# A change to a kernel

A Trainium2 kernel in raw Bass. Each change is traced through the code before it is run; then its result is given, and at the end why.

## The inputs

From the reference program:

~~~python
kernel_name = 'mk_decoder_postln_d1_seqx_r2_14f615'
~~~

The reference program's inputs, by name, type and shape:

~~~text
x: float32 [16, 512, 512]
ctx_1024: float32 [16, 512, 512]
L0_attn_Wqkv: float32 [1536, 512]
L0_attn_bqkv: float32 [1536]
L0_attn_Wproj: float32 [512, 512]
L0_attn_bproj: float32 [512]
L0_attn_scale: float32 []
L0_xattn_wqg: float32 [512]
L0_xattn_bqg: float32 [512]
L0_xattn_wkg: float32 [512]
L0_xattn_bkg: float32 [512]
L0_xattn_wvg: float32 [512]
L0_xattn_bvg: float32 [512]
L0_xattn_wql: float32 [512]
L0_xattn_bql: float32 [512]
L0_xattn_wkl: float32 [512]
L0_xattn_bkl: float32 [512]
L0_xattn_wvl: float32 [512]
L0_xattn_bvl: float32 [512]
L0_xattn_wp: float32 [512]
L0_xattn_bp: float32 [512]
L0_ffn_Wr: float32 [512, 8]
L0_ffn_br: float32 [8]
L0_ffn_W1: float32 [8, 512, 2048]
L0_ffn_b1: float32 [8, 2048]
L0_ffn_W2: float32 [8, 2048, 512]
L0_ffn_b2: float32 [8, 512]
~~~

## The kernel

This version passes the check below. Parts that the changes do not touch are left out, as marked.

~~~python
import numpy as np
import concourse.bass as bass
from concourse import mybir
from contextlib import ExitStack
F32 = mybir.dt.float32
F32R = mybir.dt.float32r
U32 = mybir.dt.uint32
ALU = mybir.AluOpType
ACT = mybir.ActivationFunctionType
AX = mybir.AxisListType
P = 128
NB = 16
T = 512
C = 512
CC = C // P
TT = T // P
HD = 32
NH = C // HD
XH = 4
DFF = 2048
FC = DFF // P
NE = 8
SEG = P // TT
SUM = 32
EPS_DEN = 0.001
EPS_LN = 1e-05
XSCALE = float(C) ** -0.5
HALVES = 2 * FC
JOBS = 3 * CC
NQ = 3
NR = 2
NW = 4
NX = 3
EARLY = 6
LAST = FC - 4
def upto(batch, per, n):
    due = min(batch * per + n, NB * per)
    return due if due > 0 else None
def inside(b):
    return 0 <= b < NB
def plan(usual, *first):
    return np.array(list(first) + [usual] * (NB - len(first)))
def at(i, h, slot):
    return next((b for b in range(max(i - 3, 0), min(i + 2, NB)) if slot[b] == HALVES * (i - b) + h), None)
def step(i, h):
    for b in range(max(i - 3, 0), min(i + 2, NB)):
        n = HALVES * (i - b) + h - int(FFN[b])
        if 0 <= n < HALVES and n % 2 == 0:
            return FC * b + n // 2
    return None
JOB = [plan(*p) for p in ((0, 0, -12, -13), (1, 1, -11, -11), (2, 2, -5, -11), (4, 4, -3, -9), (5, 6, -1, -8), (6, 7, 0, -6), (10, 11, 2, 6), (11, 12, 4, 7), (12, 13, 4, 8), (14, 15, 5, 8), (15, 16, 8, 11), (16, 17, 9, 12))]
SPLIT_1 = plan(-1, 16)
LOAD_X = plan(17)
LOAD_CTXT = plan(18)
LOAD_XT = plan(20, 20, -2)
LOAD_CTX = plan(25, 23, 23)
DEN = plan(19, 17, 18)
RALL = plan(20, 18)
SPREAD = plan(21, 20)
HIGH = plan(22, 20, 21)
LOW = plan(23, 21)
PROJECT = plan(25, 23, 25, 26)
CTX_SUM = plan(26, 24, 26, 27)
SPLIT_X = plan(29, 27, 6, 30)
NORM_1 = plan(31, 30, 31, 32)
GRAM = plan(33)
SCORES = plan(34, 33)
CTX_ROW = plan(35, 33)
X_SUM = plan(36, 34)
EXPS = plan(39, 36)
WEIGH = plan(40, 37, 41)
TURN = plan(43, 41, 44)
CONST = plan(44, 43, 45)
ATTEND = plan(45, 43, 46)
NORM_2 = plan(51, 51, 52)
MEAN = plan(54, 53, 55)
ROUTE = plan(56, 54, 57)
CHOOSE = plan(57, 57, 56)
FFN = plan(64, 62)
def build(nc, d, out):
    wq_dram = nc.dram_tensor("wq_scratch", [JOBS, P, 2 * CC * P], F32, kind="Internal").ap()
    with ExitStack() as ctx:
        def sb(name, shape, dt=F32):
            return ctx.enter_context(nc.sbuf_tensor(name, shape, dt))
        def sem(name):
            return ctx.enter_context(nc.semaphore(name))
# ... lines 87 to 89 left out
        we_hi, we_lo = sb("we_hi", [P, NW, 2 * C], F32R), sb("we_lo", [P, NW, 2 * C], F32R)
# ... lines 91 to 93 left out
        xT_hi, xT_lo = sb("xT_hi", [P, CC, T], F32R), sb("xT_lo", [P, CC, T], F32R)
# ... lines 95 to 99 left out
        X = [sb(f"x{n}", [P, TT, C]) for n in range(NX)]
# ... lines 101 to 106 left out
        WKG, BKG, WKL, BKL, WVG, BVG, WVL, BVL = range(8)
# ... lines 108 to 117 left out
        WQG, BQG, WQL, BQL, WP, BP = range(6)
# ... lines 119 to 123 left out
        nbq, wp2 = sb("nbq", [P, 2, XH]), sb("wp2", [P, XH])
        c_col = sb("c_col", [P, XH])
        parts = sb("parts", [P, 2, XH])
        s_x, s_q = sb("s_x", [P, XH]), sb("s_q", [P, 2, XH])
        neg_max, neg_scaled, e_sum, e_rec, e_rec2, k_const = (
            sb(n, [P, 2, XH]) for n in ("neg_max", "neg_scaled", "e_sum", "e_rec", "e_rec2", "k_const"))
        k_all, k_all2 = sb("k_all", [P, XH]), sb("k_all2", [P, XH])
        by_expert, part_logits = sb("by_expert", [P, P]), sb("part_logits", [P, 1])
        logits, top, found = sb("logits", [1, NE]), sb("top", [1, NE]), sb("found", [1, NE], U32)
        idx = sb("idx", [1, NB], U32)
        b1 = sb("b1", [P, 2, FC])
        stats, mv = sb("stats", [P, 3, TT, 6]), sb("mv", [P, 3, TT, 2])
        var_e, rstd, neg_m, shift = (sb(n, [P, 3, TT]) for n in ("var_e", "rstd", "neg_m", "shift"))
        M0, M1, M2, H_PS = (ctx.enter_context(nc.psum_tensor(n, [P, 512], F32)) for n in ("m0", "m1", "m2", "h_ps"))
        acc = [ctx.enter_context(nc.psum_tensor(f"acc{t}", [P, C], F32)) for t in range(TT)]
        AB = [M0, M1]
        den_ps = M0[:, 0:P]
        by_head = M2[:, :].rearrange("p (h e) -> p h e", h=XH)
        col_ps = M2[:, 0:XH * SUM].rearrange("p (h e) -> p h e", h=XH)
        mean_ps, route_ps = M2[:, 0:P], M2[0:1, 0:NE]
        TR_BANK = [M2, M0, M1, M2]
        made, masks_done, preset, heads_mm = sem("made"), sem("masks_done"), sem("preset"), sem("heads_mm")
        small_in, consts_in = sem("small_in"), sem("consts_in")
        rq_in = [sem(f"rq_in{j}") for j in range(JOBS)]
        wp_in, wphi_done, wplo_done = sem("wp_in"), sem("wphi_done"), sem("wplo_done")
# ... lines 149 to 162 left out
        mv_done = [sem(f"mv{n}_done") for n in range(3)]
        ve_done = [sem(f"ve{n}_done") for n in range(3)]
        rstd_done = [sem(f"rstd{n}_done") for n in range(3)]
        nm_done = [sem(f"nm{n}_done") for n in range(3)]
        shift_done = [sem(f"shift{n}_done") for n in range(3)]
# ... lines 168 to 175 left out
        aT_mm, kb_mm, aT_done, kb_done, x1c_done = (sem(n) for n in ("aT_mm", "kb_mm", "aT_done", "kb_done", "x1c_done"))
        out_mm, res2_done = sem("out_mm"), sem("res2_done")
        xsum_done, x2sum_done = sem("xsum_done"), sem("x2sum_done")
        mean_mm, part_done, route_mm, logit_done, top_done, found_done, idx_done = (
            sem(n) for n in ("mean_mm", "part_done", "route_mm", "logit_done", "top_done", "found_done", "idx_done"))
        tr_mm, x2hi_done, x2lo_done = sem("tr_mm"), sem("x2hi_done"), sem("x2lo_done")
        we_in = [sem(f"we_in{s}") for s in range(NR)]
        b1_in = [sem("b1_in0"), sem("b1_in1")]
        whi_done, wlo_done = sem("whi_done"), sem("wlo_done")
        up_mm, h_done, hhi_done, hlo_done, down_mm, acc_mm = (
            sem(n) for n in ("up_mm", "h_done", "hhi_done", "hlo_done", "down_mm", "acc_mm"))
        b2_done, res3_done, stored = [sem("b2_done0"), sem("b2_done1")], sem("res3_done"), sem("stored")
        JOB_MM = (k_mm, v_mm, q_mm)
        x1_rest = a_v[:, :, :, :].rearrange("p v h e -> p v (h e)")
        def bank(a, j):
            return (acc if a == 1 or a == 2 and j < EARLY else AB)[j % 2]
        def out_bank(c, t):
            return (acc[2], acc[3], H_PS, M2)[t] if c == 0 else M2
        def row_bank(c):
            return H_PS[:, :].rearrange("p (h e) -> p h e", h=XH) if c == 0 else by_head
        def numer(a):
            return X[NX - 1] if a == 1 else y
        def qk(a):
            return raw[:, :, :].rearrange("p r (s n) -> p (r s) n", s=2) if a == 1 else xT_raw
        def y_hi(a):
            return x2T_hi if a == 1 else xT_hi
        def y_lo(a):
            return x2T_lo if a == 1 else xT_lo
        def context(c):
            return X[NX - 1] if c == 1 else ctx_tok
        def staged(j):
            return (raw_q, X[1], ctx_T)[j // 4][:, j % 4, :]
        def held(j):
            if j < NQ:
                return wq[:, j, :, :, :].rearrange("p s t n -> p (s t n)")
            if j < NQ + 2 * NW:
                return (we_hi, we_lo)[(j - NQ) // NW][:, (j - NQ) % NW, :]
            return h_hi[:, :, :].rearrange("p t n -> p (t n)")
        def up_bank(b, f):
            return (H_PS, M0, M1, M2)[f - LAST] if b == NB - 1 and f >= LAST else H_PS
        def h_part(usual, last, b, f):
            return last[:, f - LAST, :] if b == NB - 1 and f >= LAST else usual[:, f % 2, :]
        block = ctx.enter_context(nc.Block())
        MADE = 11
# ... lines 220 to 222 left out
        def _(sp):
            def load_raw(j):
                sp.dma_start(staged(j), d["w_qkv"][j]).then_inc(rq_in[j], 16)
            def store_job(j):
                sp.wait_ge(wqhi_done, j + 1)
                sp.wait_ge(wqlo_done, j + 1)
                sp.dma_start(wq_dram[j], held(j).bitcast(F32)).then_inc(wq_st[j % NQ], 16)
            def load_job(a, j):
                if (due := upto(a, CC, j // 3) if j >= NQ else upto(a - 1, CC, CC)) is not None:
                    sp.wait_ge(JOB_MM[j % NQ], due)
                if a == 2:
                    sp.wait_ge(wq_st[j % NQ], 16 * CC)
                sp.dma_start(wq[:, j % NQ, :, :, :].rearrange("p s t n -> p (s t n)").bitcast(F32), wq_dram[j]).then_inc(wq_in[j % NQ], 16)
# ... lines 236 to 245 left out
            sp.dma_start(x1_rest, d["xT"][1, :, 2:4, :]).then_inc(xT1_in, 16)
            sp.dma_start(X[NX - 1][:, :, :].rearrange("p t n -> p (t n)"), d["w_proj"]).then_inc(wp_in, 16)
            sp.dma_start(X[0][:, :, :], d["x_tok"][0]).then_inc(xtok_in, 16)
            sp.dma_start(rows[:, :, :], d["rows"].broadcast_to([P, 8, C])).then_inc(consts_in, 16)
            sp.dma_start(wr[:, :], d["wr"]).then_inc(consts_in, 16)
            sp.dma_start(br[:, :], d["br"]).then_inc(consts_in, 16)
            for i in range(NB + 3):
                for h in range(HALVES):
# ... lines 254 to 256 left out
                                store_job(j)
                            if a > 1 and j + NQ < JOBS:
                                load_job(a, j + NQ)
                            if a > 0 and inside(a + 1) and j + NQ >= JOBS:
                                load_job(a + 1, j + NQ - JOBS)
                    if (z := at(i, h, FFN + 45)) is not None:
                        if z < NB - 1:
                            sp.wait_ge(norm_done, TT * z + TT)
                            sp.dma_start(out[z], X[z % NX][:, :, :]).then_inc(stored, 16)
                        else:
                            for t in range(TT):
                                sp.wait_ge(norm_done, TT * z + t + 1)
                                sp.dma_start(out[z, :, t, :], X[z % NX][:, t, :]).then_inc(stored, 16)
                    if (a := at(i, h, LOAD_X)) is not None and a > 0:
                        if (due := upto(a - NX, 16, 16)) is not None:
                            sp.wait_ge(stored, due)
                        if a == 1:
                            sp.wait_ge(wqlo_done, JOBS)
                        if a == NX - 1:
                            sp.wait_ge(g_mm, 2)
                        sp.dma_start(X[a % NX][:, :, :], d["x_tok"][a]).then_inc(xtok_in, 16)
                    if (a := at(i, h, LOAD_XT)) is not None and a > 0 and inside(a + 1):
                        sp.wait_ge(den_mm, a + 1 if a > 1 else 1)
                        sp.dma_start(xT_raw[:, :, :], d["xT"][a + 1]).then_inc(xT_in, 16)
                    if (a := at(i, h, LOAD_CTX)) is not None:
# ... lines 282 to 293 left out
                        sp.wait_ge(idx_done, c + 1)
                        expert = sp.value_load(idx[0:1, c:c + 1], min_val=0, max_val=NE - 1)
                        if (due := upto(c - 2, FC, FC)) is not None:
                            sp.wait_ge(h_done, due)
                        sp.dma_start(b1[:, c % 2, :], d["b1"][bass.ds(expert, 1)].rearrange("a p f -> p (a f)")).then_inc(b1_in[c % 2], 16)
                    if (g := step(i, h + 5)) is not None:
                        if g >= NR:
                            sp.wait_ge(wlo_done, g - NR + 1)
                        else:
                            sp.wait_ge(den_mm, 2)
                        sp.dma_start(raw[:, g % NR, :],
                                     d["w12"][bass.ds(expert, 1), g % FC].rearrange("a p n -> p (a n)")).then_inc(we_in[g % NR], 16)
            sp.wait_ge(stored, 16 * (NB - 1 + TT))
        @block.gpsimd
        def _(pool):
            for m, value in ((ident, 0.0), (ones, 1.0), (half, -0.5), (low_set, -1.0)):
                pool.memset(m[:, :], value).then_inc(made, 1)
            pool.memset(head_sum[:, :, :], 1.0).then_inc(made, 1)
            pool.memset(zeros, 0.0).then_inc(made, 1)
            twice = head_sum[:, :, :].rearrange("p t (r h) -> p t r h", r=2)
            masks = [(ident[:, :], ALU.not_equal, 1.0, 0, [[-1, P]], 1),
                     (twice, ALU.is_ge, 0.0, 0, [[P, CC], [0, 2], [-HD, NH]], 1),
                     (twice, ALU.is_ge, 0.0, HD - 1, [[-P, CC], [0, 2], [HD, NH]], -1),
                     (low_set[:, :], ALU.is_ge, 0.0, -NH, [[-SEG, TT]], 1),
                     (low_set[:, :], ALU.is_ge, 0.0, SEG - 1, [[SEG, TT]], -1)]
# ... lines 319 to 324 left out
            def rstd_of(n, b):
                pool.wait_ge(ve_done[n], b + 1)
                if (due := upto(b - 1, TT, TT)) is not None:
                    pool.wait_ge((x1_done, x2_done, norm_done)[n], due)
                pool.tensor_tensor(rstd[:, n, :], var_e[:, n, :], half[:, :], ALU.pow).then_inc(rstd_done[n], 1)
                pool.wait_ge(rstd_done[n], b + 1)
                pool.wait_ge(nm_done[n], b + 1)
                pool.tensor_tensor(shift[:, n, :], neg_m[:, n, :], rstd[:, n, :], ALU.mult).then_inc(shift_done[n], 1)
            def rstd_of_tile(t):
                z, one = NB - 1, slice(t, t + 1)
                pool.wait_ge(ve_done[2], z + t + 1)
                pool.tensor_tensor(rstd[:, 2, one], var_e[:, 2, one], half[:, one], ALU.pow).then_inc(rstd_done[2], 1)
                pool.wait_ge(rstd_done[2], z + t + 1)
                pool.wait_ge(nm_done[2], z + t + 1)
                pool.tensor_tensor(shift[:, 2, one], neg_m[:, 2, one], rstd[:, 2, one], ALU.mult).then_inc(shift_done[2], 1)
            def tile_sum(b, done):
                x = X[b % NX]
                pool.tensor_tensor(x_sum[:, :], x[:, 0, :], x[:, 1, :], ALU.add).then_inc(done, 1)
                for t in range(2, TT):
                    pool.wait_ge(done, (TT - 1) * (b - 1) + t - 1)
                    pool.tensor_tensor(x_sum[:, :], x_sum[:, :], x[:, t, :], ALU.add).then_inc(done, 1)
            def diagonal(col, n, done):
                pool.tensor_copy(parts[:, 0, :].bitcast(F32R), col[:, :]).then_inc(high_done, 1)
                pool.wait_ge(high_done, n + 1)
                pool.tensor_tensor(parts[:, 1, :], col[:, :], parts[:, 0, :], ALU.subtract).then_inc(low_done, 1)
                pool.wait_ge(low_done, n + 1)
                pool.tensor_tensor(diag[:, :, :, :].rearrange("p s h e -> p (s h) e"),
                                   ident[:, :].unsqueeze(1).broadcast_to([P, 2 * XH, P]),
                                   parts[:, :, :].rearrange("p s h -> p (s h)").unsqueeze(2).broadcast_to([P, 2 * XH, P]),
                                   ALU.mult).then_inc(done, 1)
            def mix(i, h):
                if (b := at(i, h, FFN)) is not None:
                    pool.wait_ge(idx_done, b + 1)
                    expert = pool.value_load(idx[0:1, b:b + 1], min_val=0, max_val=NE - 1)
                    pool.wait_ge(tr_mm, CC * b + CC)
                    pool.dma_start(X[b % NX][:, :, :], d["b2"][bass.ds(expert, 1), :].unsqueeze(1).broadcast_to([P, TT, C]),
                                   accum_op=ALU.add).then_inc(b2_done[b % 2], 16)
                if (a := at(i, h, NORM_1 + 1)) is not None:
                    pool.wait_ge(x1_done, TT * a + TT)
                    if (due := upto(a - 1, 1, 1)) is not None:
                        pool.wait_ge(mean_mm, due)
                    if a > 0:
                        tile_sum(a, xsum_done)
                if (c := at(i, h, WEIGH + 2)) is not None:
                    pool.wait_ge(kall2_done, c + 1)
                    pool.wait_ge(c_mm, c + 1)
                    pool.wait_ge(diag_done, c + 1)
                    diagonal(k_all2, 2 * c + 1, diag2_done)
                if (z := at(i, h, FFN + 43)) is not None:
                    if z < NB - 1:
                        rstd_of(2, z)
                    else:
                        for t in range(TT):
                            rstd_of_tile(t)
                if (c := at(i, h, CONST + 1)) is not None and c > 0:
                    pool.wait_ge(kb_done, c)
                    pool.wait_ge(g_mm, c + 1)
                    pool.wait_ge(xsum_done, (TT - 1) * c)
                    for t in range(TT):
                        pool.tensor_tensor(X[c % NX][:, t, :], X[c % NX][:, t, :], const_b[:, :], ALU.add).then_inc(x1c_done, 1)
                if (a := at(i, h, LOAD_X + 1)) is not None:
                    pool.wait_ge(xtok_in, 16 * a + 16)
                    pool.dma_start(X[a % NX][:, :, :], d["b_proj"].broadcast_to([P, TT, C]), accum_op=ALU.add).then_inc(xb_done, 16)
                if (c := at(i, h, NORM_2)) is not None:
                    rstd_of(1, c)
                    pool.wait_ge(x2_done, TT * c + TT)
                    pool.wait_ge(sx_mm, c + 1)
                    if c > 0:
                        tile_sum(c, x2sum_done)
                if (a := at(i, h, CTX_SUM + 1)) is not None:
                    pool.wait_ge(csum_done, XH * a + XH)
                    if (due := upto(a - 1, 1, 1)) is not None:
                        pool.wait_ge(kb_mm, due)
                    if (due := upto(a - 1, 1, 1)) is not None:
                        pool.wait_ge(diag2_done, due)
                    diagonal(c_col, 2 * a, diag_done)
                if (a := at(i, h, NORM_1)) is not None:
                    rstd_of(0, a)
# ... lines 403 to 406 left out
        def _(act):
            def split_job(j):
                act.wait_ge(rq_in[j], 16)
                act.activation(held(j)[:, 0:C], staged(j), ACT.Copy).then_inc(wqhi_done, 1)
            def feature(a, cc, n):
                mm, done, col = ((k_mm, ek_done, CC + cc), (q_mm, eq_done, cc))[n]
                act.wait_ge(mm, CC * a + cc + 1)
                if n == 0:
                    if (due := upto(a, CC, cc)) is not None:
                        act.wait_ge(q_done, due)
                else:
                    act.wait_ge(k_done, CC * a + cc + 1)
                ps = bank(a, 3 * cc + 2 * n)
                act.activation(e_f[:, :], ps[:, :], ACT.Exp, bias=sb_qkv[:, col:col + 1], scale=scale[:, 0:1]).then_inc(done, 1)
                act.activation(r_f[:, :], ps[:, :], ACT.Relu, bias=sb_qkv[:, col:col + 1], scale=scale[:, 0:1]).then_inc(done, 1)
            def split_x(a):
                act.wait_ge(xT_in, 16 * a - 16)
                if (due := upto(a - 1 if a > 2 else 0, TT, TT)) is not None:
                    act.wait_ge(proj_mm, due)
                for n in range(2):
                    act.activation(xT_hi[:, 2 * n:2 * n + 2, :], xT_raw[:, 2 * n:2 * n + 2, :], ACT.Copy).then_inc(xhi_done, 1)
            def normalise(n, b):
                x = X[b % NX]
                for t in range(TT if n == 2 or b > 0 else 2):
                    if n == 2 and b == NB - 1:
                        act.wait_ge(shift_done[n], b + t + 1)
                    elif t == 0:
                        act.wait_ge(shift_done[n], b + 1)
                    act.activation(x[:, t, :], x[:, t, :], ACT.Identity, bias=shift[:, n, t:t + 1],
                                   scale=rstd[:, n, t:t + 1]).then_inc((x1_done, x2_done, norm_done)[n], 1)
            def high_part(a, cc):
                act.wait_ge(y_done, CC * a + cc + 1)
                act.activation(y_hi(a)[:, cc, :], numer(a)[:, cc, :], ACT.Copy).then_inc(yhi_done, 1)
            def exps(c, v):
                act.wait_ge(nmax_done, 2 * c + v + 1)
                if (due := upto(c - 1, 4 * XH, 4 * XH)) is not None:
                    act.wait_ge(av_done, due)
                for h in range(XH):
                    act.activation(s_a[:, v, h, :], s_a[:, v, h, :], ACT.Exp, bias=neg_scaled[:, v, h:h + 1],
                                   scale=XSCALE, accum_out=e_sum[:, v, h:h + 1]).then_inc(exp_done, 1)
            def split_x2(b, j):
                act.wait_ge(tr_mm, CC * b + j + 1)
                if b == 0:
                    act.wait_ge(proj_mm, 2 * TT)
                if (due := upto(b - 1, FC, FC)) is not None:
                    act.wait_ge(up_mm, due)
                act.activation(x2T_hi[:, j, :], TR_BANK[j][:, :], ACT.Copy).then_inc(x2hi_done, 1)
            def split_w(g):
                act.wait_ge(we_in[g % NR], 16 * (g // NR) + 16)
                if g >= NW:
                    act.wait_ge(down_mm, g - NW + 1)
                elif g == 0:
                    act.wait_ge(q_mm, 2 * CC)
                    for n in range(NQ):
                        act.wait_ge(wq_st[n], 16 * CC)
                act.activation(we_hi[:, g % NW, :], raw[:, g % NR, :], ACT.Copy).then_inc(whi_done, 1)
            def hidden(b, f):
                n = FC * b + f
                act.wait_ge(up_mm, n + 1)
                if f == 0:
                    act.wait_ge(b1_in[b % 2], 16 * (b // 2) + 16)
                if n >= 2:
                    act.wait_ge(hlo_done, n - 1)
                act.activation(hid[:, f % 2, :], up_bank(b, f)[:, :], ACT.Relu, bias=b1[:, b % 2, f:f + 1]).then_inc(h_done, 1)
                act.wait_ge(h_done, n + 1)
                if b == NB - 1 and f >= LAST:
                    act.wait_ge(proj_mm, NB * TT)
                elif n >= 2:
                    act.wait_ge(down_mm, n - 1)
                act.activation(h_part(h_hi, xT_hi, b, f), hid[:, f % 2, :], ACT.Copy).then_inc(hhi_done, 1)
            def mix(i, h):
                if (b := at(i, h, FFN)) is not None:
# ... lines 479 to 571 left out
        def _(dve):
            def split_job(j):
                dve.wait_ge(wqhi_done, j + 1)
                dve.tensor_tensor(held(j)[:, C:], staged(j), held(j)[:, 0:C].bitcast(F32), ALU.subtract).then_inc(wqlo_done, 1)
            def split_x(a):
                for n in range(2):
                    ns = slice(2 * n, 2 * n + 2)
                    dve.wait_ge(xhi_done, 2 * a + n + 3)
                    if (due := upto(a - 1 if a > 2 else 0, TT, TT)) is not None:
                        dve.wait_ge(proj_mm, due)
                    dve.tensor_tensor(xT_lo[:, ns, :], xT_raw[:, ns, :], xT_hi[:, ns, :].bitcast(F32), ALU.subtract).then_inc(xlo_done, 1)
            def keys(a, cc):
                dve.wait_ge(ek_done, 2 * CC * a + 2 * cc + 2)
                if (due := upto(a, CC, cc)) is not None:
                    dve.wait_ge(qk_done, due)
                dve.scalar_tensor_tensor(k_sum[:, :], e_f[:, :], 1.0, r_f[:, :], ALU.min, ALU.add).then_inc(k_done, 1)
            def values(a, cc):
                dve.wait_ge(v_mm, CC * a + cc + 1)
                dve.wait_ge(k_done, CC * a + cc + 1)
                if (due := upto(a, CC, cc)) is not None:
                    dve.wait_ge(num_done, due)
                dve.scalar_tensor_tensor(kv_sum[:, :], bank(a, 3 * cc + 1)[:, :], b_qkv[:, 2 * CC + cc:2 * CC + cc + 1],
                                         k_sum[:, :], ALU.add, ALU.mult).then_inc(kv_done, 1)
                dve.wait_ge(kv_done, CC * a + cc + 1)
                dve.tensor_tensor_scan(k_sum[:, :], k_sum[:, :], k_sum[:, :], 0.0, ALU.add, ALU.bypass).then_inc(kc_done, 1)
                dve.tensor_tensor_scan(kv_sum[:, :], kv_sum[:, :], kv_sum[:, :], 0.0, ALU.add, ALU.bypass).then_inc(kvc_done, 1)
            def queries(a, cc):
                dve.wait_ge(eq_done, 2 * CC * a + 2 * cc + 2)
                if (due := upto(a, CC, cc)) is not None:
                    dve.wait_ge(num_done, due)
                dve.scalar_tensor_tensor(q[:, :], e_f[:, :], 1.0, r_f[:, :], ALU.min, ALU.add).then_inc(q_done, 1)
                dve.wait_ge(q_done, CC * a + cc + 1)
                dve.wait_ge(kc_done, CC * a + cc + 1)
                if a == 1:
                    dve.wait_ge(wqlo_done, NR * 2)
                else:
                    dve.wait_ge(xlo_done, 2 * a + 4)
                dve.tensor_tensor(qk(a)[:, cc, :], q[:, :], k_sum[:, :], ALU.mult).then_inc(qk_done, 1)
            def numerator(a, cc):
                dve.wait_ge(q_done, CC * a + cc + 1)
                dve.wait_ge(kvc_done, CC * a + cc + 1)
                if a == 1:
                    dve.wait_ge(wplo_done, 1)
                elif a > 1:
                    dve.wait_ge(g_mm, a if a > 2 else 1)
                dve.tensor_tensor(numer(a)[:, cc, :], q[:, :], kv_sum[:, :], ALU.mult).then_inc(num_done, 1)
            def denominator(a):
                dve.wait_ge(den_mm, a + 1)
                if (due := upto(a - 1, TT, TT)) is not None:
                    dve.wait_ge(rall_done, due)
                dve.tensor_scalar(den[:, :].bitcast(F32), den_ps, EPS_DEN, None, ALU.max).then_inc(den_max, 1)
                dve.wait_ge(den_max, a + 1)
                dve.reciprocal(rden[:, :], den[:, :].bitcast(F32)).then_inc(rden_done, 1)
                dve.wait_ge(rden_done, 3 * a + 1)
                dve.tensor_copy(den[:, :], rden[:, :]).then_inc(rden_done, 1)
                dve.wait_ge(rden_done, 3 * a + 2)
                dve.scalar_tensor_tensor(rden[:, :], den[:, :].bitcast(F32), low_rows[:, 0:1], rden[:, :],
                                         ALU.mult, ALU.add).then_inc(rden_done, 1)
            def times_reciprocal(a, cc):
                dve.wait_ge(rb_mm, CC * a + cc + 1)
                dve.wait_ge(num_done, CC * a + cc + 1)
                dve.tensor_tensor(numer(a)[:, cc, :], numer(a)[:, cc, :], AB[(cc + 1) % 2][:, :], ALU.mult).then_inc(y_done, 1)
            def low_part(a, cc):
                dve.wait_ge(yhi_done, CC * a + cc + 1)
                dve.tensor_tensor(y_lo(a)[:, cc, :], numer(a)[:, cc, :], y_hi(a)[:, cc, :].bitcast(F32), ALU.subtract).then_inc(ylo_done, 1)
            def statistics(n, b, t):
                done = (res1_done, res2_done, res3_done)[n]
                dve.wait_ge(done, TT * b + t + 1)
                if (due := upto(b - 1, TT, TT)) is not None:
                    dve.wait_ge(mv_done[n], due)
                dve.bn_stats(stats[:, n, t, :], X[b % NX][:, t, :]).then_inc(st_done[n], 1)
            def moments(n, b, tiles=range(TT)):
                for t in tiles:
                    dve.wait_ge(st_done[n], TT * b + t + 1)
                    if t == 0:
                        if (due := upto(b - 1, 1, 1)) is not None:
                            dve.wait_ge(shift_done[n], due)
                    dve.bn_aggr(mv[:, n, t, :], stats[:, n, t, :]).then_inc(mv_done[n], 1)
                some = slice(tiles[0], tiles[-1] + 1)
                dve.wait_ge(mv_done[n], TT * b + some.stop)
                dve.tensor_scalar(var_e[:, n, some], mv[:, n, some, 1], EPS_LN, None, ALU.add).then_inc(ve_done[n], 1)
                dve.tensor_scalar(neg_m[:, n, some], mv[:, n, some, 0], -1.0, None, ALU.mult).then_inc(nm_done[n], 1)
            def normalise_rest(n):
                dve.wait_ge(shift_done[n], 1)
                for t in range(2, TT):
                    dve.tensor_scalar(X[0][:, t, :], X[0][:, t, :], rstd[:, n, t:t + 1], shift[:, n, t:t + 1],
                                      ALU.mult, ALU.add).then_inc((x1_done, x2_done)[n], 1)
            def residual1(a, t):
                dve.wait_ge(proj_mm, TT * a + t + 1)
                dve.wait_ge(xb_done, 16 * a + 16)
                x = X[a % NX][:, t, :]
                dve.tensor_tensor(x, AB[(t + 1) % 2][:, :], x, ALU.add).then_inc(res1_done, 1)
            def residual2(c, t):
                dve.wait_ge(out_mm, TT * c + t + 1)
                if c > 0:
                    dve.wait_ge(x1c_done, TT * (c - 1) + t + 1)
                x = X[c % NX][:, t, :]
                dve.tensor_tensor(x, out_bank(c, t)[:, :], x, ALU.add).then_inc(res2_done, 1)
            def residual3(z, t):
                if t < TT - 1:
                    dve.wait_ge(acc_mm, (TT - 1) * z + t + 1)
                else:
                    dve.wait_ge(down_mm, FC * z + (FC if z < NB - 1 else LAST + 1))
                dve.wait_ge(b2_done[z % 2], 16 * (z // 2) + 16)
                x = X[z % NX][:, t, :]
                dve.tensor_tensor(x, acc[t][:, :], x, ALU.add).then_inc(res3_done, 1)
            def row(n):
                return rows[:, n, :].rearrange("p (h e) -> p h e", h=XH)
            def per_channel(col):
                return col.unsqueeze(2).broadcast_to([P, XH, P])
            def scores_inner(c):
                dve.wait_ge(g_mm, c + 1)
                if (due := upto(c - 1, 4 * XH, 4 * XH)) is not None:
                    dve.wait_ge(av_done, due)
                for v, wqv in enumerate((WQG, WQL)):
                    dve.tensor_tensor(s_a[:, v, :, :], by_head, per_channel(cols[:, wqv, :]), ALU.mult).then_inc(sc_done, 1)
            def scores_ctx(c):
                dve.wait_ge(cb_done, c + 1)
                for v, bq in enumerate((BQG, BQL)):
                    dve.tensor_tensor(a_v[:, v, :, :], c_sb[:, :, :], per_channel(cols[:, bq, :]), ALU.mult).then_inc(sc_done, 1)
                dve.wait_ge(sc_done, 12 * c + 4)
                for v in range(2):
                    dve.tensor_tensor(s_a[:, v, :, :], s_a[:, v, :, :], a_v[:, v, :, :], ALU.add).then_inc(sc_done, 1)
                for v, wk in enumerate((WKG, WKL)):
                    dve.wait_ge(sc_done, 12 * c + 5 + v)
                    dve.tensor_tensor(s_a[:, v, :, :], s_a[:, v, :, :], row(wk), ALU.mult).then_inc(sc_done, 1)
            def token_sums(c):
                dve.wait_ge(sx_done, c + 1)
                dve.tensor_tensor(s_q[:, 0, :], s_x[:, :], cols[:, WQG, :], ALU.mult).then_inc(sq_done, 1)
                dve.tensor_tensor(s_q[:, 1, :], s_x[:, :], cols[:, WQL, :], ALU.mult).then_inc(sq_done, 1)
                dve.wait_ge(sq_done, 3 * c + 2)
                dve.tensor_tensor(s_q[:, :, :], s_q[:, :, :], nbq[:, :, :], ALU.add).then_inc(sq_done, 1)
            def scores_bias(c):
                dve.wait_ge(sq_done, 3 * c + 3)
                dve.wait_ge(sc_done, 12 * c + 6)
                for v, bk in enumerate((BKG, BKL)):
                    dve.tensor_tensor(a_v[:, v, :, :], row(bk), per_channel(s_q[:, v, :]), ALU.mult).then_inc(sc_done, 1)
            def scores_max(c):
                for v in range(2):
                    dve.wait_ge(sc_done, 12 * c + 9 + v)
                    dve.tensor_tensor(s_a[:, v, :, :], s_a[:, v, :, :], a_v[:, v, :, :], ALU.add).then_inc(sc_done, 1)
                for v in range(2):
                    dve.wait_ge(sc_done, 12 * c + 11 + v)
                    dve.reduce_max(neg_max[:, v, :], s_a[:, v, :, :], AX.X).then_inc(max_done, 1)
                for v in range(2):
                    dve.wait_ge(max_done, 2 * c + v + 1)
                    dve.tensor_scalar(neg_scaled[:, v, :], neg_max[:, v, :], -XSCALE, None, ALU.mult).then_inc(nmax_done, 1)
            def weigh(c, v):
                dve.wait_ge(exp_done, 2 * XH * c + (v + 1) * XH)
                dve.reciprocal(e_rec[:, v, :], e_sum[:, v, :]).then_inc(rec_done, 1)
                dve.wait_ge(rec_done, 2 * c + v + 1)
                dve.tensor_tensor(e_rec2[:, v, :], e_rec[:, v, :], wp2[:, :], ALU.mult).then_inc(rec2_done, 1)
                dve.wait_ge(rec2_done, 2 * c + v + 1)
                if (due := upto(c - 1, 1, 1)) is not None:
# ... lines 726 to 747 left out
            def logit_parts(e):
                dve.wait_ge(mean_mm, e + 1)
                if (due := upto(e - 1, 1, 1)) is not None:
                    dve.wait_ge(part_done, due)
                    dve.wait_ge(route_mm, due)
                dve.scalar_tensor_tensor(by_expert[:, :], mean_ps, 1.0 / T, wr[:, :], ALU.mult, ALU.mult,
                                         accum_out=part_logits[:, 0:1]).then_inc(part_done, 1)
            def choose(e):
                dve.wait_ge(route_mm, e + 1)
                dve.tensor_tensor(logits[:, :], route_ps, br[:, :], ALU.add).then_inc(logit_done, 1)
                dve.wait_ge(logit_done, e + 1)
                dve.max(top[:, :], logits[:, :]).then_inc(top_done, 1)
                dve.wait_ge(top_done, e + 1)
                dve.max_index(found[:, :], top[:, :], logits[:, :]).then_inc(found_done, 1)
                dve.wait_ge(found_done, e + 1)
                dve.tensor_copy(idx[0:1, e:e + 1], found[:, 0:1]).then_inc(idx_done, 1)
            def split_x2(b, j):
                dve.wait_ge(x2hi_done, CC * b + j + 1)
                if (due := upto(b - 1, FC, FC)) is not None:
                    dve.wait_ge(up_mm, due)
                dve.tensor_tensor(x2T_lo[:, j, :], TR_BANK[j][:, :], x2T_hi[:, j, :].bitcast(F32), ALU.subtract).then_inc(x2lo_done, 1)
            def split_w(g):
                dve.wait_ge(whi_done, g + 1)
                if g >= NW:
                    dve.wait_ge(down_mm, g - NW + 1)
                dve.tensor_tensor(we_lo[:, g % NW, :], raw[:, g % NR, :], we_hi[:, g % NW, :].bitcast(F32), ALU.subtract).then_inc(wlo_done, 1)
            def hidden(b, f):
                n = FC * b + f
                dve.wait_ge(hhi_done, n + 1)
                if b == NB - 1 and f >= LAST:
                    dve.wait_ge(proj_mm, NB * TT)
                elif n >= 2:
                    dve.wait_ge(down_mm, n - 1)
                dve.tensor_tensor(h_part(h_lo, xT_lo, b, f), hid[:, f % 2, :], h_part(h_hi, xT_hi, b, f).bitcast(F32), ALU.subtract).then_inc(hlo_done, 1)
# ... lines 782 to 863 left out
            for t in range(CC):
                dve.wait_ge(xhi_done, t + 1)
                dve.tensor_tensor(xT_lo[:, t, :], xT_raw[:, t, :], xT_hi[:, t, :].bitcast(F32), ALU.subtract).then_inc(xlo_done, 1)
                if t != 2:
                    split_job(min(t, 2))
            dve.wait_ge(small_in, 16 * 3)
            dve.tensor_scalar(sb_qkv[:, :], b_qkv[:, :], scale[:, 0:1], None, ALU.mult).then_inc(preset, 1)
            dve.tensor_scalar(nbq[:, 0, :], cols[:, BQG, :], float(T), None, ALU.mult).then_inc(preset, 1)
            dve.tensor_scalar(nbq[:, 1, :], cols[:, BQL, :], float(T), None, ALU.mult).then_inc(preset, 1)
            dve.tensor_scalar(wp2[:, :], cols[:, WP, :], 2.0, None, ALU.mult).then_inc(preset, 1)
            dve.wait_ge(made, MADE)
            dve.reduce_sum(low_rows[:, :], low_set[:, :], AX.X).then_inc(preset, 1)
            dve.wait_ge(preset, 5)
            for i in range(NB + 3):
                for h in range(HALVES):
                    mix(i, h)
                    if (g := step(i, h + 2)) is not None and g < NB * FC - 1:
                        split_w(g)
                    if (g := step(i, h - 1)) is not None:
                        if g == NB * FC - FC + LAST + 1:
                            split_w(NB * FC - 1)
                        hidden(g // FC, g % FC)
                    if (z := at(i, h, FFN + 33)) is not None:
                        for t in range(TT):
                            residual3(z, t)
                            if z == NB - 1:
                                statistics(2, z, t)
                                moments(2, z, [t])
        @block.tensor
        def _(pe):
            def keep_busy(bank, n):
                for _ in range(n):
                    pe.matmul(bank[:, 0:P], ones[:, :], ones[:, :], start=True, stop=True)
            def qkv(a, cc, part):
                j = 3 * cc + part
                if a == 0:
                    pe.wait_ge(wqhi_done, j + 1)
                    pe.wait_ge(wqlo_done, j + 1)
                if a > 1:
                    pe.wait_ge(wq_in[j % NQ], 16 * (CC * (a - 2) + cc + 1))
                if part == 0 and cc > 0:
# ... lines 905 to 925 left out
            def denominator(a):
                pe.wait_ge(qk_done, CC * a + CC)
                pe.wait_ge(kv_done, CC * a + CC)
                if a == 1:
                    pe.wait_ge(res1_done, TT)
                for cc in range(CC):
                    for s in range(TT):
                        last = pe.matmul(M0[s * SEG:s * SEG + SEG, 0:P], head_sum[:, cc, :], qk(a)[:, cc, s * P:s * P + P],
                                         start=(cc == 0), stop=(cc == CC - 1))
                last.then_inc(den_mm, 1)
            def spread_reciprocal(a, cc):
                if cc == 0:
                    pe.wait_ge(rall_done, TT * a + TT)
                    pe.wait_ge(eq_done, 2 * CC * a + 2 * CC)
                if cc == 1:
                    pe.wait_ge(den_max, a + 1)
                if cc >= 2:
                    pe.wait_ge(y_done, CC * a + cc - 1)
                pe.matmul(AB[(cc + 1) % 2][:, :], head_all[:, cc, :], rden_all[:, :], start=True, stop=True).then_inc(rb_mm, 1)
# ... lines 945 to 960 left out
            def gram(c):
                pe.wait_ge(x1_done, TT * c + TT)
                pe.wait_ge(ctx_in, 16 * c + 16)
                if (due := upto(c - 1, TT, TT)) is not None:
                    pe.wait_ge(res2_done, due)
                if (due := upto(c - 1, CC, CC)) is not None:
                    pe.wait_ge(x2lo_done, due)
                for h in range(XH):
                    hs = slice(h * P, h * P + P)
                    for t in range(TT):
                        last = pe.matmul(by_head[:, h, :], X[c % NX][:, t, hs], context(c)[:, t, hs], start=(t == 0), stop=(t == TT - 1))
                last.then_inc(g_mm, 1)
            def ctx_sums(c):
                pe.wait_ge(diag_done, c + 1)
                if c > 0:
                    pe.wait_ge(sc_done, 12 * c + 2)
                pe.matmul(row_bank(c), ones_r[:, :], diag[:, 0, :, :], start=True, stop=False)
                pe.matmul(row_bank(c), ones_r[:, :], diag[:, 1, :, :], start=False, stop=True).then_inc(c_mm, 1)
# ... lines 979 to 993 left out
            def means(e):
                pe.wait_ge(res2_done, TT * e + TT)
                if e > 0:
                    pe.wait_ge(x2sum_done, (TT - 1) * e)
                for t in range(TT if e == 0 else 1):
                    if e == 0:
                        pe.wait_ge(x2_done, t + 1)
                    for j in range(CC):
                        js = slice(j * P, j * P + P)
                        last = pe.matmul(mean_ps[j * SEG:j * SEG + SEG, :], ones[:, 0:SEG], X[0][:, t, js] if e == 0 else x_sum[:, js],
                                         start=(t == 0), stop=(t == TT - 1 or e > 0))
                last.then_inc(mean_mm, 1)
            def route(e):
                if e == 0:
                    pe.wait_ge(experts_done, 1)
                pe.wait_ge(part_done, e + 1)
                pe.matmul(route_ps, part_logits[:, :], expert_sum[:, :], start=True, stop=True).then_inc(route_mm, 1)
            def attention_T(c):
                pe.wait_ge(asum_done, c + 1)
                pe.wait_ge(sx_done, c + 1)
                for h in range(XH):
                    last = pe.transpose(M2[:, h * P:h * P + P], a_v[:, 0, h, :], ident[:, :])
                last.then_inc(aT_mm, 1)
            def constants(c):
                pe.wait_ge(diag2_done, c + 1)
                pe.wait_ge(aT_done, c + 1)
                for t in range(TT if c == 0 else 1):
                    ps = out_bank(c, t)[:, :].rearrange("p (h e) -> p h e", h=XH)
                    pe.matmul(ps, ones_r[:, :], diag[:, 0, :, :], start=True, stop=False)
                    last = pe.matmul(ps, ones_r[:, :], diag[:, 1, :, :], start=False, stop=(c > 0))
                last.then_inc(kb_mm, 1)
# ... lines 1025 to 1037 left out
            def transpose_x2(b, j):
                if j == 0:
                    pe.wait_ge(x2_done, TT * b + TT)
                    pe.wait_ge(logit_done, b + 1)
                if j in (1, 2):
                    if (due := upto(b + 1, TT, TT + 1 - j)) is not None:
                        pe.wait_ge(res1_done, due)
                if j == 3:
                    pe.wait_ge(x2lo_done, CC * b + 1)
                for t in range(TT):
                    last = pe.transpose(TR_BANK[j][:, t * P:t * P + P], X[b % NX][:, t, j * P:j * P + P], ident[:, :])
                last.then_inc(tr_mm, 1)
# ... lines 1050 to 1066 left out
            def down(b, f):
# ... lines 1068 to 1070 left out
                for t in range(TT):
                    ts = slice(t * P, t * P + P)
                    if f == 0:
                        if (due := upto(b - 1, TT, t + 1)) is not None:
                            pe.wait_ge(res3_done, due)
                        if b == 0 and t == 0:
                            pe.wait_ge(kv_done, 2 * CC + EARLY // 3)
                        if b == 0 and t == 1:
                            pe.wait_ge(eq_done, 4 * CC + 2 * (EARLY // 3))
                    for n, (hx, wx) in enumerate(((h_hi, we_hi), (h_hi, we_lo), (h_lo, we_hi))):
                        last = pe.matmul(acc[t][:, :], hx[:, f % 2, ts], wx[:, g % NW, C:], start=(f == 0 and n == 0),
                                         stop=(f == FC - 1 and n == 2))
                    if f == FC - 1 and t < TT - 1:
                        last.then_inc(acc_mm, 1)
                last.then_inc(down_mm, 1)
            def down_last():
                b = NB - 1
                early = [(t, f) for t in range(2) for f in range(LAST, FC - 1)] + [(t, FC - 1) for t in range(2)]
                for t, f in early + [(t, f) for t in range(2, TT) for f in range(LAST, FC)]:
                    ts = slice(t * P, t * P + P)
                    g = FC * b + f
                    if t == 0:
                        pe.wait_ge(hhi_done, g + 1)
                        pe.wait_ge(hlo_done, g + 1)
                    for n, (hx, wx) in enumerate(((xT_hi, we_hi), (xT_hi, we_lo), (xT_lo, we_hi))):
                        last = pe.matmul(acc[t][:, :], hx[:, f - LAST, ts], wx[:, g % NW, C:], start=False,
                                         stop=(f == FC - 1 and n == 2))
                    if f == FC - 1:
                        last.then_inc(acc_mm if t < TT - 1 else down_mm, 1)
            def mix(i, h):
                if (b := at(i, h, FFN)) is not None:
                    transpose_x2(b, 3)
                for j, slot in enumerate(JOB):
                    if (a := at(i, h, slot)) is not None:
                        qkv(a, j // 3, j % 3)
                if (c := at(i, h, GRAM)) is not None:
                    gram(c)
                if (c := at(i, h, CTX_ROW)) is not None:
                    ctx_sums(c)
                if (c := at(i, h, X_SUM)) is not None:
                    x_sums(c)
                if (c := at(i, h, TURN)) is not None:
                    if c == 0:
                        keep_busy(acc[2], 8)
                    attention_T(c)
                if (c := at(i, h, CONST)) is not None:
                    constants(c)
                for t in range(TT):
                    if (c := at(i, h, ATTEND + t)) is not None:
                        attend(c, t)
                if (a := at(i, h, DEN)) is not None:
                    if a == 0:
                        pe.wait_ge(masks_done, 3)
                        keep_busy(M2, 14)
                    denominator(a)
                for n in range(2):
                    if (a := at(i, h, SPREAD + n)) is not None:
                        spread_reciprocal(a, 2 * n)
                        spread_reciprocal(a, 2 * n + 1)
                if (c := at(i, h, MEAN)) is not None:
                    means(c)
                if (c := at(i, h, ROUTE)) is not None:
                    route(c)
                if (c := at(i, h, FFN - 1)) is not None:
                    for j in range(3):
                        transpose_x2(c, j)
                for t in range(TT):
                    if (a := at(i, h, PROJECT + t)) is not None:
                        project(a, t)
# ... lines 1140 to 1157 left out
def kernel(**inputs):
# ... lines 1159 to 1162 left out
    def tokens(x):
        return x.reshape(NB, TT, P, C).transpose(0, 2, 1, 3)
    def channels(x):
        return x.transpose(0, 2, 1).reshape(NB, CC, P, T).transpose(0, 2, 1, 3)
    def column(v):
        return v.reshape(-1, P).T
    def weights(w):
        return w.T.reshape(CC, P, -1).transpose(1, 0, 2)
# ... lines 1171 to 1196 left out
    for name, a in laid.items():
        a = np.ascontiguousarray(a)
        arrays[f"in_{name}"] = a
        d[name] = nc.dram_tensor(f"in_{name}", a.shape, mybir.dt.from_np(a.dtype), kind="ExternalInput").ap()
    out = nc.dram_tensor("out_dram", (NB, P, TT, C), F32, kind="ExternalOutput").ap()
# ... lines 1202 to 1206 left out
~~~

## The check

Each version is built for the chip and then run in the instruction-level simulator with its race detector on. The run must end, and the outputs must be finite and agree with the reference within bounds. A version can fail by a data race, a semaphore race, a deadlock, NaN or inf, wrong values, a read of memory that it has not written, or a refusal by the build. The simulator fills memory that was never written with NaN and refuses most reads of bytes that still belong to an earlier tile.

## Change 1, to the kernel above

~~~diff
--- before.py
+++ after.py
@@ -33,6 +33,7 @@
 NX = 3
 EARLY = 6
 LAST = FC - 4
+HC = C // 2
 def upto(batch, per, n):
     due = min(batch * per + n, NB * per)
     return due if due > 0 else None
@@ -133,6 +134,7 @@
         idx = sb("idx", [1, NB], U32)
         b1 = sb("b1", [P, 2, FC])
         stats, mv = sb("stats", [P, 3, TT, 6]), sb("mv", [P, 3, TT, 2])
+        half_stats = sb("half_stats", [P, 2, 6])
         var_e, rstd, neg_m, shift = (sb(n, [P, 3, TT]) for n in ("var_e", "rstd", "neg_m", "shift"))
         M0, M1, M2, H_PS = (ctx.enter_context(nc.psum_tensor(n, [P, 512], F32)) for n in ("m0", "m1", "m2", "h_ps"))
         acc = [ctx.enter_context(nc.psum_tensor(f"acc{t}", [P, C], F32)) for t in range(TT)]
@@ -185,6 +187,7 @@
         up_mm, h_done, hhi_done, hlo_done, down_mm, acc_mm = (
             sem(n) for n in ("up_mm", "h_done", "hhi_done", "hlo_done", "down_mm", "acc_mm"))
         b2_done, res3_done, stored = [sem("b2_done0"), sem("b2_done1")], sem("res3_done"), sem("stored")
+        left_mm, half_sum, half_st, right_done = sem("left_mm"), sem("half_sum"), sem("half_st"), sem("right_done")
         JOB_MM = (k_mm, v_mm, q_mm)
         x1_rest = a_v[:, :, :, :].rearrange("p v h e -> p v (h e)")
         def bank(a, j):
@@ -266,7 +269,10 @@
                         else:
                             for t in range(TT):
                                 sp.wait_ge(norm_done, TT * z + t + 1)
-                                sp.dma_start(out[z, :, t, :], X[z % NX][:, t, :]).then_inc(stored, 16)
+                                cs = slice(0, C if t < TT - 1 else HC)
+                                sp.dma_start(out[z, :, t, cs], X[z % NX][:, t, cs]).then_inc(stored, 16)
+                            sp.wait_ge(right_done, 1)
+                            sp.dma_start(out[z, :, TT - 1, HC:], X[z % NX][:, TT - 1, HC:]).then_inc(stored, 16)
                     if (a := at(i, h, LOAD_X)) is not None and a > 0:
                         if (due := upto(a - NX, 16, 16)) is not None:
                             sp.wait_ge(stored, due)
@@ -303,7 +309,7 @@
                             sp.wait_ge(den_mm, 2)
                         sp.dma_start(raw[:, g % NR, :],
                                      d["w12"][bass.ds(expert, 1), g % FC].rearrange("a p n -> p (a n)")).then_inc(we_in[g % NR], 16)
-            sp.wait_ge(stored, 16 * (NB - 1 + TT))
+            sp.wait_ge(stored, 16 * (NB - 1 + TT + 1))
         @block.gpsimd
         def _(pool):
             for m, value in ((ident, 0.0), (ones, 1.0), (half, -0.5), (low_set, -1.0)):
@@ -432,7 +438,8 @@
                         act.wait_ge(shift_done[n], b + t + 1)
                     elif t == 0:
                         act.wait_ge(shift_done[n], b + 1)
-                    act.activation(x[:, t, :], x[:, t, :], ACT.Identity, bias=shift[:, n, t:t + 1],
+                    cs = slice(0, HC if n == 2 and b == NB - 1 and t == TT - 1 else C)
+                    act.activation(x[:, t, cs], x[:, t, cs], ACT.Identity, bias=shift[:, n, t:t + 1],
                                    scale=rstd[:, n, t:t + 1]).then_inc((x1_done, x2_done, norm_done)[n], 1)
             def high_part(a, cc):
                 act.wait_ge(y_done, CC * a + cc + 1)
@@ -675,6 +682,23 @@
                 dve.wait_ge(b2_done[z % 2], 16 * (z // 2) + 16)
                 x = X[z % NX][:, t, :]
                 dve.tensor_tensor(x, acc[t][:, :], x, ALU.add).then_inc(res3_done, 1)
+            def last_tile():
+                z, t = NB - 1, TT - 1
+                x = X[z % NX][:, t, :]
+                for n, done in enumerate((left_mm, down_mm)):
+                    cs = slice(n * HC, n * HC + HC)
+                    dve.wait_ge(done, 1 if n == 0 else FC * z + LAST + 1)
+                    dve.tensor_tensor(x[:, cs], acc[t][:, cs], x[:, cs], ALU.add).then_inc(half_sum, 1)
+                    dve.wait_ge(half_sum, n + 1)
+                    dve.bn_stats(half_stats[:, n, :], x[:, cs]).then_inc(half_st, 1)
+                dve.wait_ge(half_st, 2)
+                dve.bn_aggr(mv[:, 2, t, :], half_stats[:, :, :].rearrange("p n s -> p (n s)")).then_inc(mv_done[2], 1)
+                dve.wait_ge(mv_done[2], TT * z + TT)
+                dve.tensor_scalar(var_e[:, 2, t:TT], mv[:, 2, t:TT, 1], EPS_LN, None, ALU.add).then_inc(ve_done[2], 1)
+                dve.tensor_scalar(neg_m[:, 2, t:TT], mv[:, 2, t:TT, 0], -1.0, None, ALU.mult).then_inc(nm_done[2], 1)
+                dve.wait_ge(shift_done[2], z + TT)
+                dve.tensor_scalar(x[:, HC:], x[:, HC:], rstd[:, 2, t:TT], shift[:, 2, t:TT],
+                                  ALU.mult, ALU.add).then_inc(right_done, 1)
             def row(n):
                 return rows[:, n, :].rearrange("p (h e) -> p h e", h=XH)
             def per_channel(col):
@@ -884,11 +908,13 @@
                             split_w(NB * FC - 1)
                         hidden(g // FC, g % FC)
                     if (z := at(i, h, FFN + 33)) is not None:
-                        for t in range(TT):
+                        for t in range(TT if z < NB - 1 else TT - 1):
                             residual3(z, t)
                             if z == NB - 1:
                                 statistics(2, z, t)
                                 moments(2, z, [t])
+                        if z == NB - 1:
+                            last_tile()
         @block.tensor
         def _(pe):
             def keep_busy(bank, n):
@@ -1089,6 +1115,8 @@
                 for t, f in early + [(t, f) for t in range(2, TT) for f in range(LAST, FC)]:
                     ts = slice(t * P, t * P + P)
                     g = FC * b + f
+                    if t == TT - 1 and f >= FC - 2:
+                        continue
                     if t == 0:
                         pe.wait_ge(hhi_done, g + 1)
                         pe.wait_ge(hlo_done, g + 1)
@@ -1096,7 +1124,16 @@
                         last = pe.matmul(acc[t][:, :], hx[:, f - LAST, ts], wx[:, g % NW, C:], start=False,
                                          stop=(f == FC - 1 and n == 2))
                     if f == FC - 1:
-                        last.then_inc(acc_mm if t < TT - 1 else down_mm, 1)
+                        last.then_inc(acc_mm, 1)
+                for half_n, done in enumerate((left_mm, down_mm)):
+                    ts, cs = slice(C - P, C), slice(half_n * HC, half_n * HC + HC)
+                    ws = slice(C + half_n * HC, C + half_n * HC + HC)
+                    for f in range(FC - 2, FC):
+                        g = FC * b + f
+                        for n, (hx, wx) in enumerate(((xT_hi, we_hi), (xT_hi, we_lo), (xT_lo, we_hi))):
+                            last = pe.matmul(acc[TT - 1][:, cs], hx[:, f - LAST, ts], wx[:, g % NW, ws], start=False,
+                                             stop=(half_n == 1 and f == FC - 1 and n == 2))
+                    last.then_inc(done, 1)
             def mix(i, h):
                 if (b := at(i, h, FFN)) is not None:
                     transpose_x2(b, 3)
~~~

### Trace

1. Hunks in order.
 - `HC = C // 2` is 256.
 - `half_stats` is a new SBUF buffer of [P, 2, 6], 48 bytes per partition.
 - Four new semaphores: `left_mm`, `half_sum`, `half_st`, `right_done`.
 - SP: the last batch stores tile 3 as columns 0:256 and, after `right_done`, columns 256:512. The final `stored` wait becomes 16*(15+4+1).
 - ACT `normalise`: for n=2, b=15, t=3 only columns 0:HC are written.
 - DVE: `last_tile()` replaces `residual3`/`statistics`/`moments` for tile 3 of batch 15.
 - PE `down_last`: for t=3, f=14 and 15 move out of the loop and are done by column halves of `acc[3]`, with `left_mm` after the left half and `down_mm` after the right.

2. Matmul coverage. LAST is 12. The loop list gives t=2,3 the steps f=12..15; `if t == TT - 1 and f >= FC - 2: continue` leaves f=12, 13 for t=3 at full width. The halves loop covers f=14, 15. `ts = slice(C - P, C)` is 384:512, equal to t=3's slice. `ws` is 512:768 and then 768:1024, matching `wx[..., C:]` split in two. `h_part` puts f=14 at index 2 and f=15 at index 3, and `f - LAST` gives the same. Each column therefore receives the same products in the same order, with `start=False` throughout, so no bits are cleared.

3. Are operand waits lost by the skip? The waits on `hhi_done` and `hlo_done` stand under `if t == 0`, and t=0 runs all of f=12..15 in the `early` list, so step 15 is waited for before any half matmul. The skip at t=3 loses no wait.

4. Semaphore counts. `acc_mm` is raised for t=0, 1, 2 at f=15; `residual3` waits 3*15+t+1 = 46..48, unchanged. `down_mm`: the ordinary `down` calls contribute one per step; the old final wait was FC*z+LAST+1 = 253, and the new one in `last_tile` is the same 253, reached by the right half's single increment. `left_mm` goes 0 to 1. `half_sum` and `half_st` reach 1 and 2, both from DVE alone, and each sum is waited for before its `bn_stats`.

5. Statistics chain. `mv_done[2]` gets one per tile, so tile 3's `bn_aggr` brings it to 64, the waited TT*z+TT. `ve_done[2]` and `nm_done[2]`: one per batch for 15 batches, then one per tile, so tile 3 gives 19 = z+3+1, as `rstd_of_tile(3)` waits. `shift_done[2]` reaches 19 = z+TT, which DVE waits for and ACT waits for as b+t+1. Two 256-element `bn_stats` records of 6 values merge into one mean and variance; `half_stats` is written in both slots before `half_st` 2. No cycle shows: Pool needs only `ve_done` and `nm_done`, both raised before DVE's wait.

6. Right-half normalise. DVE writes `x[:, HC:]` in place with rstd and shift of tile 3, after `shift_done[2]` 19; that increment comes after Pool's `rstd_done` wait. ACT writes columns 0:256 only. The two are disjoint, and both `bn_stats` reads of x ended before `half_st` 2.

7. Stores. For t=0..2 SP stores full tiles, for t=3 columns 0:256 after `norm_done` 64, then columns 256:512 after `right_done`. `stored` total: 15 batches, four, and one more: 20 increments of 16 = 320, the new final wait. The b2 accumulation is covered because `residual3(15, 0)` waits on `b2_done` earlier on the same engine.

8. `res3_done` and `st_done[2]` now lack their 64th increments. `down` waits `upto(b - 1, TT, t + 1)`, which for b=15 is at most 60, and `moments` never runs for tile 3. The printed waits are all still met.

9. PSUM sharing in the new split. `acc[3]` is [P, 512] fp32: 2 KiB per partition, one whole bank. PE runs six matmuls into columns 0:256, the last raising `left_mm`, and issues at once, with no wait between, six more into `acc[TT - 1][:, 256:512]`. DVE, on `dve.wait_ge(left_mm, 1)`, runs `dve.tensor_tensor(x[:, cs], acc[t][:, cs], x[:, cs], ...)`, reading columns 0:256 of the same bank. Does any line order PE's right half after that read? PE's halves loop has no `wait_ge`; `half_sum` is waited on by DVE only. So the read and the six writes are unordered.

10. Do disjoint columns make this safe? The Trainium skill's PSUM page says two engines may not touch the same bank and 32-partition quadrant at once, disjoint columns included, that the hardware does not arbitrate, and that colliding reads mostly return wrong data. Both accesses span all 128 partitions, so all four quadrants are shared. The Trainium skill's TensorE page puts a 256-column matmul at roughly 0.1 µs or more; six outlast the start of the DVE read, so overlap is practically certain, not a rare interleaving.

11. Contrast with the old lines: tile 3 was read only after the last `down_mm`, once all of PE's writes into `acc[3]` had finished. `transpose_x2` with its waits on `logit_done` and `x2lo_done` likewise guards reuse of M2 by bank. The left half is also read before its group's `stop=True`, which is given only in the right half; the Trainium skill says that hardware allows a synchronised read of a partial sum.

12. Forecast. Coverage, counts, statistics and stores all close. What remains is step 9: DVE reading the left half of bank `acc[3]` while PE writes the right half of that bank, with nothing ordering them. That should be reported as a PSUM bank conflict by the race detector, ahead of any value comparison.

Verdict before the run: it fails with a data race (chance of passing: 13 in 100).

### Result

The version failed with a data race.

~~~text
PsumBankConflict: PSUM bank conflict (core 0): DVE READ(acc3) and the earlier PE WRITE(acc3) both use PSUM bank 7, partitions 0-31, and nothing orders them: the earlier instruction is PE instruction #10885 and engine DVE is only synchronized with PE instructions through #10879.
Prior Instruction I-27998 :  PE Matmult out=[dt.float32@acc3_set+256:[[512, 128], [1, 256]]] in=[dt.float32r@we_hi_set+3840:[[4096, 128], [1, 256]], dt.float32r@xT_lo_set+1920:[[2048, 128], [1, 128]]] start_tensor_calc=False stop_tensor_calc=True tile_size=(128, 128) tile_position=(0, 0)  update:S[down_mm]++1
Current Instruction I-14556 : DVE TensorTensor wait:S[left_mm]>=1 out=[dt.float32@x0_set+1536:[[2048, 128], [1, 256]]] in=[dt.float32@acc3_set:[[512, 128], [1, 256]], dt.float32@x0_set+1536:[[2048, 128], [1, 256]]] op=AluOpType.add  update:S[half_sum]++1
~~~

## Trying a fix

Step 9 found it: bank 7 is `acc3`; PE #10885 is the right half's last matmul, raising `down_mm`, while DVE's left read waits only for `left_mm`. Giving the right half's last two steps their own bank keeps the overlap; `H_PS` is drained by then.

~~~diff
--- before.py
+++ after.py
@@ -686,8 +686,8 @@
                 z, t = NB - 1, TT - 1
                 x = X[z % NX][:, t, :]
-                for n, done in enumerate((left_mm, down_mm)):
-                    cs = slice(n * HC, n * HC + HC)
+                for n, (done, ps) in enumerate(((left_mm, acc[t]), (down_mm, H_PS))):
+                    cs, add = slice(n * HC, n * HC + HC), slice(n * HC, C)
                     dve.wait_ge(done, 1 if n == 0 else FC * z + LAST + 1)
-                    dve.tensor_tensor(x[:, cs], acc[t][:, cs], x[:, cs], ALU.add).then_inc(half_sum, 1)
+                    dve.tensor_tensor(x[:, add], ps[:, add], x[:, add], ALU.add).then_inc(half_sum, 1)
                     dve.wait_ge(half_sum, n + 1)
                     dve.bn_stats(half_stats[:, n, :], x[:, cs]).then_inc(half_st, 1)
@@ -1129,9 +1129,11 @@
                     ts, cs = slice(C - P, C), slice(half_n * HC, half_n * HC + HC)
                     ws = slice(C + half_n * HC, C + half_n * HC + HC)
+                    ps = (acc[TT - 1], H_PS)[half_n]
                     for f in range(FC - 2, FC):
                         g = FC * b + f
                         for n, (hx, wx) in enumerate(((xT_hi, we_hi), (xT_hi, we_lo), (xT_lo, we_hi))):
-                            last = pe.matmul(acc[TT - 1][:, cs], hx[:, f - LAST, ts], wx[:, g % NW, ws], start=False,
-                                             stop=(half_n == 1 and f == FC - 1 and n == 2))
+                            last = pe.matmul(ps[:, cs], hx[:, f - LAST, ts], wx[:, g % NW, ws],
+                                             start=(half_n == 1 and f == FC - 2 and n == 0),
+                                             stop=(f == FC - 1 and n == 2))
                     last.then_inc(done, 1)
             def mix(i, h):
~~~

After `left_mm` PE never touches `acc3` again, so DVE may add its full width; the right remainder comes from `H_PS` after `down_mm`. PE's wait for the last `hhi_done` covers ACT's reads of `H_PS`. The first `half_sum` wait orders the two adds, and all counts stay. Risks are a left-out use of `H_PS`, the right columns of `acc3` being read without their own stop, and a hidden fault in the new tail; rounding differs only slightly. Chance of passing: 86 in 100.

The patched version passed the check.

The run confirms that moving the right half's last two steps to `H_PS` removes the conflict, and it shows no further fault; the patched version was not run on a chip. The patch cures the fault. Both column halves and the overlap stay; it gives up only the use of `acc[3]` for every partial sum, and DVE now adds all 512 columns first and the right 256 again. That `H_PS` has no use in left-out lines at that point was a guess, admitted as a risk.

## Why change 1 failed

The deciding rule is from a skill page, PSUM, and the message enforces it: two engines may not use one bank and quadrant at once, disjoint columns included. Before the change, the wait on `down_mm` held DVE's only read of tile 3 until PE had finished with the bank.

A chip would be harmed too if the accesses overlap: the PSUM page measured PE write against VectorE read as `PSUM_COLLISION` with mostly wrong reads (this kernel on a chip: not run).

The trace in hindsight. The forecast was right. Step 9 decided it: `left_mm` is the latest PE increment that DVE waits for before the left read, and the right-half loop contains no wait. Step 10 supplied the bank rule. Its timing of about 0.1 µs per 256-column matmul is an estimate from the skill page (256/2.4 + 2.5, about 109 ns), and its "practically certain" overlap was not measured. The deciding steps 9 and 10 hold. The failing run leaves the coverage, counts and stores of steps 2 to 8 untested, because the checker stopped first; the patched version keeps the same stores, semaphore counts and statistics chain, and passes.

To carry over. When two of TensorE, VectorE and ScalarE use parts of one PSUM tile, even disjoint columns, check whether both parts lie in the same bank and share a partition quadrant. If they do, the two accesses need an order, whether they read or write. Here a semaphore after the first half does not order the read against the second half's writes.
